# A change to a kernel

A Trainium2 kernel in raw Bass. Each change is traced through the code before it is run; then its result is given, and at the end why.

## The inputs

From the reference program:

~~~python
kernel_name = 'mk_recurrent_d2_jaxref_r4_9887a3'
~~~

The reference program's inputs, by name, type and shape:

~~~text
L0_attn_hidden_states: float32 [8, 1024, 256]
L0_attn_W_xz: float32 [256, 512]
L0_attn_W_dt: float32 [256, 256]
L0_attn_b_dt: float32 [256]
L0_attn_A_log: float32 [256, 16]
L0_attn_W_B: float32 [256, 16]
L0_attn_W_C: float32 [256, 16]
L0_attn_D_skip: float32 [256]
L0_attn_W_out: float32 [256, 256]
L0_attn_v_th: float32 [256]
L0_ffn_kernel: bfloat16 [256, 256]
L0_ffn_input_scale: float32 [1]
L0_ffn_kernel_scale: float32 [1]
L0_ffn_bias: bfloat16 [256]
L1_attn_Wq: float32 [128, 256]
L1_attn_bq: float32 [128]
L1_attn_Wk: float32 [128, 256]
L1_attn_bk: float32 [128]
L1_attn_Wv: float32 [128, 256]
L1_attn_bv: float32 [128]
L1_attn_Wa: float32 [1, 256]
L1_attn_ba: float32 [1]
L1_attn_Wb: float32 [1, 256]
L1_attn_bb: float32 [1]
L1_attn_Wg: float32 [128, 256]
L1_attn_bg: float32 [128]
L1_attn_Wo: float32 [256, 128]
L1_attn_bo: float32 [256]
L1_ffn_q_w: float32 [256, 256]
L1_ffn_q_b: float32 [256]
L1_ffn_k_w: float32 [256, 128]
L1_ffn_k_b: float32 [128]
L1_ffn_v_w: float32 [256, 128]
L1_ffn_v_b: float32 [128]
L1_ffn_o_w: float32 [256, 256]
L1_ffn_o_b: float32 [256]
L1_ffn_router_w: float32 [256, 8]
L1_ffn_router_b: float32 [8]
L1_ffn_w1: float32 [8, 256, 512]
L1_ffn_b1: float32 [8, 512]
L1_ffn_w2: float32 [8, 512, 256]
L1_ffn_b2: float32 [8, 256]
~~~

## The kernel

This version passes the check below. Parts that the changes do not touch are left out, as marked.

~~~python
from contextlib import ExitStack
import numpy as np
import concourse.bass as bass
from concourse import mybir
F32 = mybir.dt.float32
F32R = mybir.dt.float32r
BF16 = mybir.dt.bfloat16
I32 = mybir.dt.int32
U32 = mybir.dt.uint32
ALU = mybir.AluOpType
ACT = mybir.ActivationFunctionType
AX = mybir.AxisListType
B, T, D = 8, 1024, 256
N = B * T
P = 128
H = D // P
S = 16
TILE = 512
SUB = TILE // P
NT = N // TILE
NP = N // P
C = 128
NH, HD = 16, 8
E, FF = 8, 512
EPS = 1e-5
FP8_MAX_TIE = 464.0
LOG_A, LOG_G, BETA, EXP_G, NEG_EXP_G, TO_END_BETA, EXP_END = range(7)
NDEC = 7
SCRATCH = {
    "dec": ([P, NP, 7], "float32"),
    "xn0": ([N, D], "float32"), "x_t": ([H, P, N], "float32"), "z_t": ([H, P, N], "float32"),
    "dt_t": ([H, P, N], "float32"), "u_t": ([H, P, N], "float32"), "xq_t": ([H, P, N], "bfloat16"),
    "bc": ([2 * S, N], "float32"), "y_t": ([H, P, N], "float32"), "xmax": ([P, NP], "float32"),
    "x1": ([N, D], "float32"), "moments1": ([P, 2, NP], "float32"),
    "qd": ([N, C], "float32"), "kd": ([N, C], "float32"), "vd": ([N, C], "float32"),
    "ab": ([P, NP, 2], "float32"), "gate_t": ([C, N], "float32"),
# ... lines 37 to 43 stand in the diff
    def __init__(self, sem, per):
        self.sem, self.per, self.base, self.n = sem, per, 0, 0
    def begin(self, i):
        self.base, self.n = i * self.per, 0
    def end(self):
        assert self.n == self.per, (self.n, self.per)
    def link(self, eng, ins):
        self.mark(ins)
        self.wait(eng)
    def mark(self, ins):
        self.n += 1
        ins.then_inc(self.sem, 1)
    def wait(self, eng):
        eng.wait_ge(self.sem, self.base + self.n)
def pairs(eng, count):
    with eng.Fori(0, count // 2) as turn:
        for par in range(2):
            yield turn * 2 + par, par
def one_ahead(eng, step, count=NT):
    with eng.Fori(0, count // 2 - 1) as turn:
        for par in range(2):
            step(turn * 2 + par, par, True)
    step(count - 2, 0, True)
    step(count - 1, 1, False)
def well_ahead(eng, step, count=NT):
    with eng.Fori(0, count // 2 - 2) as turn:
# ... lines 70 to 73 left out
class Memory:
# ... lines 75 to 77 left out
    def settle(self, eng):
        eng.sem_inc(self.settled, 1)
    def sb(self, name, shape, dt=F32):
        return self.ctx.enter_context(self.nc.sbuf_tensor(f"{self.phase}_{name}", shape, dt))
    def ps(self, name, shape, dt=F32):
        return self.ctx.enter_context(self.nc.psum_tensor(f"{self.phase}_{name}", shape, dt))
    def sem(self, name):
        return self.nc.alloc_semaphore(name=f"{self.phase}_{name}")
# ... lines 86 to 89 left out
def spread(ap, n):
    return ap.rearrange("(a n) -> a n", a=1).to_broadcast([P, n])
# ... lines 92 to 96 left out
def ssm_inputs(nc, A):
    with ExitStack() as ctx:
        m = Memory(nc, ctx, "si")
        two = range(2)
        wxz, wdt, wbc = m.sb("wxz", [P, H, 2 * D]), m.sb("wdt", [P, H, D]), m.sb("wbc", [P, H, 2 * S])
        bdt, sin, rsin = m.sb("bdt", [P, H]), m.sb("sin", [P, 1]), m.sb("rsin", [P, 1])
        ident = m.sb("ident", [P, P])
        x, xn = ([m.sb(f"{n}{k}", [P, SUB, D]) for k in two] for n in ("x", "xn"))
# ... lines 105 to 143 left out
        with nc.Block() as block:
            @block.sync
            def _(sp):
                def load(i, par):
                    sp.dma_start(x[par][:], x_in[i, :, :, :]).then_inc(x_loaded[par], 16)
                def store(i, par, ready, name, buf, sems):
                    sp.wait_ge(ready, i + 1)
                    m.settle(sp)
                    sp.dma_start(tile(name, i), buf[par][:]).then_inc(sems[par], 16)
                def rows_out(i, par, then_load):
                    sp.wait_ge(xn_ready, i + 1)
                    m.settle(sp)
# ... lines 156 to 158 left out
                def step(i, par):
# ... lines 160 to 164 left out
                    m.settle(sp)
# ... lines 166 to 189 left out
            def _(pool):
# ... lines 191 to 193 left out
                def deviation(i):
                    pool.wait_ge(var_ready, i + 1)
                    pool.wait_ge(xn_ready, i)
                    m.settle(pool)
# ... lines 198 to 212 left out
            def _(dve):
                def variance(i, par):
# ... lines 215 to 218 left out
                    m.settle(dve)
# ... lines 220 to 272 left out
                dve.reciprocal(rsin[:], sin[:]).then_inc(rsin_ready, 1)
# ... lines 274 to 310 left out
            def _(pe):
# ... lines 312 to 324 left out
                def step(i, par):
# ... lines 326 to 337 left out
                    for h in range(H):
                        last = project(psZ[:, h, :], [wxz[:, k, D + h * P:D + (h + 1) * P] for k in range(H)], xnT)
# ... lines 340 to 351 left out
def ssm_scan(nc, A):
# ... lines 353 to 358 left out
    with ExitStack() as ctx:
        m = Memory(nc, ctx, "sc")
        two, three = range(2), range(3)
# ... lines 362 to 394 left out
        with nc.Block() as block:
            @block.sync
            def _(sp):
# ... lines 398 to 407 left out
                def c_load(b, n):
                    row = A["bc"].rearrange("r (b a t) -> b r a t", a=1, t=T)[b, S + n, :, :]
                    sp.dma_start(c_row[n % ROWS][:], row.to_broadcast([P, T])).then_inc(c_loaded[n % ROWS], 16)
                def row_load(b, d):
                    row = A["bc"].rearrange("r (b a t) -> b r a t", a=1, t=T)[b, MIXED[d], :, :]
                    sp.dma_start(b_row[d % 2][:], row.to_broadcast([P, T])).then_inc(row_loaded[d % 2], 16)
                def store(b, h):
                    sp.wait_ge(y_ready, b * H + (h + 1))
                    m.settle(sp)
                    sp.dma_start(unit("y_t", b, h), y[h][:]).then_inc(y_st, 16)
                def batch(b, k, place):
                    for n in range(S):
# ... lines 420 to 427 left out
                        if n + ROWS < S or place < 3:
                            sp.wait_ge(prod_ready, done)
                            m.settle(sp)
# ... lines 431 to 466 left out
            def _(act):
                def turned(b, k, h):
# ... lines 469 to 477 left out
                def batch(b, k, place):
                    for n in range(S):
                        for h in two:
# ... lines 481 to 484 left out
                            if own in (TURN + 2, TURN + 3) and place < 3:
                                turned(b + 1, 1 - k, own - (TURN + 2))
# ... lines 487 to 501 left out
                turned(0, 0, 0)
# ... lines 503 to 505 left out
                turned(0, 0, 1)
# ... lines 507 to 609 left out
def ssm_output(nc, A):
    with ExitStack() as ctx:
        m = Memory(nc, ctx, "so")
        wout, kern, kq = m.sb("wout", [P, H, D]), m.sb("kern", [P, H, D], BF16), m.sb("kq", [P, H, D], BF16)
        kv, ke, kr = m.sb("kv", [P, H, D]), m.sb("ke", [P, H, D]), m.sb("kr", [P, H, D])
        vth, vbias = m.sb("vth", [P, H]), m.sb("vbias", [P, H])
        bias = m.sb("bias", [P, D], BF16)
        scales, rscale, both = m.sb("scales", [P, 2]), m.sb("rscale", [P, 2]), m.sb("both", [P, 1])
        xmax, per_tok, bad = m.sb("xmax", [P, NP]), m.sb("per_tok", [P, NP]), m.sb("bad", [P, NP])
        two, SETS = range(2), 4
        y, z, xq = ([m.sb(f"{n}{k}", [P, H, TILE], t) for k in range(SETS)] for n, t in (("y", F32), ("z", F32), ("xq", BF16)))
        x, xn = ([m.sb(f"{n}{k}", [P, SUB, D]) for k in two] for n in ("x", "xn"))
        spike, open_, a = ([m.sb(f"{n}{k}", [P, H, TILE]) for k in two] for n in ("spike", "open", "a"))
        ysp, zsp = m.sb("ysp", [P, H, TILE]), m.sb("zsp", [P, H, TILE])
        g1, grec = ([m.sb(f"{n}{k}", [P, SUB, D], BF16) for k in two] for n in ("g1_", "grec"))
        g0, gs, gden, g = (m.sb(n, [P, SUB, D], BF16) for n in ("g0", "gs", "gden", "g"))
        glog, sg = m.sb("glog", [P, SUB, D]), m.sb("sg", [P, SUB, D])
        s, x1 = ([m.sb(f"{n}{k}", [P, SUB, D]) for k in two] for n in ("s", "x1"))
        psO, psG = ([m.ps(f"{n}{k}", [P, SUB, D]) for k in two] for n in ("psO", "psG"))
# ... lines 629 to 638 left out
        def rows(name, i):
# ... lines 640 to 652 left out
        with nc.Block() as block:
            @block.sync
            def _(sp):
# ... lines 656 to 658 left out
                sp.dma_start(bias[:], spread(A["bias"], D)).then_inc(weights, 16)
# ... lines 660 to 666 left out
                def load_x(i, par):
                    sp.dma_start(x[par][:], rows("x", i)).then_inc(x_loaded[par], 16)
                    sp.dma_start(xn[par][:], rows("xn0", i)).then_inc(x_loaded[par], 16)
                def store(i, par):
                    sp.wait_ge(x1_ready, i + 1)
                    m.settle(sp)
                    sp.dma_start(rows("x1", i), x1[par][:]).then_inc(x1_st[par], 16)
                def step(i, k):
# ... lines 675 to 678 left out
                    if not known(i) or i + SETS < NT:
                        sp.wait_ge(a_ready, i + 1)
                        sp.wait_ge(g_psum, i + 1)
                        m.settle(sp)
# ... lines 683 to 756 left out
            def _(dve):
# ... lines 758 to 760 left out
                own.link(dve, dve.reciprocal(rscale[:], scales[:]))
# ... lines 762 to 839 left out
        self.sem, self.names, self.at = sem, names, 0
# ... lines 841 to 848 left out
def over_chunks(ap, n=SUB):
    return ap.rearrange("p (a d) -> p a d", a=1).to_broadcast([P, n, ap.shape[-1]])
def delta_inputs(nc, A):
    WIDE = 2 * C + 2
    with ExitStack() as ctx:
        m = Memory(nc, ctx, "di")
        two = range(2)
# ... lines 856 to 861 left out
        x, xn = ([m.sb(f"{n}{k}", [P, SUB, D]) for k in two] for n in ("x", "xn"))
# ... lines 863 to 877 left out
        turned, x_head, x_rest = m.sem("turned"), m.sem("x_head"), m.sem("x_rest")
# ... lines 879 to 881 left out
        PART_DMAS, WEIGHTS = 2 * (NH // 4), 14
        def rows(name, i):
# ... lines 884 to 902 left out
        with nc.Block() as block:
            @block.sync
            def _(sp):
                def load(i, par):
                    sp.dma_start(x[par][:], rows("x1", i)).then_inc(loaded[par], 16)
                def step(i, par, b):
                    if has(i, 3):
                        sp.wait_ge(xn_ready, SUB * i + 2 * SUB)
                        m.settle(sp)
                        load(i + 3, 1 - par)
                    sp.wait_ge(f_ready, 3 * i + 1)
                    m.settle(sp)
                    sp.dma_start(A["gate_t"].rearrange("c (i t) -> i c t", t=TILE)[i, :, :], gate[par][:]).then_inc(gate_st[par], 16)
                    sp.wait_ge(tok_ready, SUB * i + SUB)
                    m.settle(sp)
                    sp.dma_start(rows("qd", i), tok[par][:, :, 0, 0:C]).then_inc(tok_st[par], 16)
                    sp.dma_start(rows("vd", i), tok[par][:, :, 1, 0:C]).then_inc(tok_st[par], 16)
                    sp.dma_start(rows("vf", i), tok[par][:, :, 1, C:2 * C]).then_inc(tok_st[par], 16)
# ... lines 921 to 923 left out
                    m.settle(sp)
                    for n, name in enumerate(("qs", "ks")):
                        for j in range(NH // 4):
# ... lines 927 to 929 left out
                    m.settle(sp)
                    sp.dma_start(rows("kd", i), khat[par][:]).then_inc(khat_st[par], 16)
# ... lines 932 to 949 left out
                m.settle(sp)
# ... lines 951 to 955 left out
                for sems, n in ((tok_st, 4), (khat_st, 1), (gate_st, 1), (part_st, PART_DMAS)):
                    for k in two:
                        sp.wait_ge(sems[k], 16 * n * NT // 2)
                        m.settle(sp)
            @block.gpsimd
            def _(pool):
# ... lines 962 to 964 left out
                def deviation(i):
                    pool.wait_ge(var_ready, SUB * i + SUB)
                    later(pool, xn_ready, SUB * i)
                    m.settle(pool)
# ... lines 969 to 971 left out
                def norm(i):
# ... lines 973 to 976 left out
                    m.settle(pool)
# ... lines 978 to 989 left out
            def _(act):
# ... lines 991 to 995 left out
                def head(i, par):
                    act.wait_ge(turned, i + 1)
# ... lines 998 to 1008 left out
                def step(i, par, b):
# ... lines 1010 to 1014 left out
                    act.activation(qk[:, 0, :], psF[1][:], ACT.Identity, bias=fqs[:, 0:1], scale=float(HD) ** -0.5).then_inc(f_ready, 1)
# ... lines 1016 to 1026 left out
            def _(pe):
                pe.wait_ge(ident_made, 2)
                def turn(i, par):
# ... lines 1030 to 1034 left out
                    last.then_inc(turned, 1)
# ... lines 1036 to 1066 left out
            def _(dve):
                dve.memset(wraw[:, :, 1, 2 * C:WIDE], 0.0).then_inc(padded, 1)
                dve.memset(btok[:, 1, 2 * C:WIDE], 0.0).then_inc(padded, 1)
                def variance(i, par):
# ... lines 1071 to 1075 left out
                    m.settle(dve)
                    for s in range(SUB):
                        dve.bn_aggr(mv[:, s, :], stats[:, s, :]).then_inc(var_ready, 1)
                def normalise(i, par):
                    dve.wait_ge(rstd_ready, i + 1)
                    later(dve, turned, i - 1)
# ... lines 1082 to 1117 left out
                dve.tensor_scalar(fqs[:], fqb[:], float(HD) ** -0.5, None, ALU.mult).then_inc(fqs_ready, 1)
# ... lines 1119 to 1125 left out
def delta_invert(nc, A):
    with ExitStack() as ctx:
# ... lines 1128 to 1133 left out
        mag, soft, la, be = (m.sb(n, [P, NP]) for n in ("mag", "soft", "la", "be"))
# ... lines 1135 to 1137 left out
        two = range(2)
# ... lines 1139 to 1168 left out
        def stored(eng, sem, t, per=1):
            if not isinstance(t, int) or t:
                eng.wait_ge(sem, t * (16 * per))
        def rows(name, i):
# ... lines 1173 to 1175 left out
        with nc.Block() as block:
            @block.sync
            def _(sp):
                sp.dma_start(ab[:], A["ab"]).then_inc(ab_in, 16)
                def load(t):
                    for par in two:
                        last_turn(pe_f[par], sp, t, "qgT")
                        m.settle(sp)
                        i = t * 2 + par
                        sp.dma_start(kd[par][:], rows("kd", i)).then_inc(loaded[par], 16)
                        sp.dma_start(qd[par][:], rows("qd", i)).then_inc(loaded[par], 16)
                def front_out(t):
                    for par in two:
                        for at, stage, name, buf in ((dve_f, "kt", "kt", kt), (act_f, "qt", "qt", qt), (pool_f, "dm", "dm", dm),
                                                     (act_f, "qgt", "qgt", qgt)):
                            at[par].wait(sp, t, stage)
                            m.settle(sp)
                            sp.dma_start(mats(name, t * 2 + par), buf[par][:]).then_inc(front_st[par], 16)
                def inverse_out(t):
                    for par in two:
                        dve_d[par].wait(sp, t, "y2")
                        m.settle(sp)
# ... lines 1198 to 1213 left out
            def _(pool):
# ... lines 1215 to 1240 left out
                m.settle(pool)
# ... lines 1242 to 1338 left out
            def _(pe):
# ... lines 1340 to 1348 left out
                def turned(dst, src):
# ... lines 1350 to 1352 left out
                def turned_k(t):
                    for par in two:
# ... lines 1355 to 1357 left out
                        pe_f[par].done(turned(psF[par], kd[par]), "kT")
                def turned_q(t):
                    for par in two:
                        dve_f[par].wait(pe, t, "kt")
                        pe_f[par].done(turned(psF[par], qd[par]), "qT")
# ... lines 1363 to 1372 left out
                def turned_qg(t):
                    for par in two:
                        act_f[par].wait(pe, t, "qg")
                        dve_f[par].wait(pe, t, "nf")
                        pe_f[par].done(turned(psF[par], qg[par]), "qgT")
                def turned_n(t):
                    for par in two:
                        act_f[par].wait(pe, t, "qgt")
                        pe_f[par].done(turned(psF[par], nf[par]), "nT")
                def level(t, l):
                    cur = (l + 1) % 2
                    for par in two:
# ... lines 1385 to 1387 left out
                        pe_d[par].done(turned(ps[par][1], X[par][cur]), f"xt{l}")
# ... lines 1389 to 1445 left out
            def _(dve):
# ... lines 1447 to 1455 left out
                dve.reciprocal(dec[:, :, BETA], be[:]).then_inc(pre_dve, 1)
# ... lines 1457 to 1543 left out
def delta_chunks(nc, A):
# ... lines 1545 to 1547 left out
    with ExitStack() as ctx:
        m = Memory(nc, ctx, "dc")
        W = [P, SUB, P]
        dec, wo, bo = m.sb("dec", [P, NP, NDEC]), m.sb("wo", [P, D]), m.sb("bo", [P, D])
# ... lines 1552 to 1556 left out
        out = [m.sb(f"out{k}", [P, SUB, D]) for k in range(2)]
        psK, psW, psWT, psA, psS, psO = (m.ps(n, W) for n in ("psK", "psW", "psWT", "psA", "psS", "psO"))
        psOut = m.ps("psOut", [P, SUB, D])
# ... lines 1560 to 1566 left out
        def before(at, eng, turn, q, name, steps=1):
# ... lines 1568 to 1578 left out
        def place(name, c, g):
            if name == "gate":
                return A["gate_t"].rearrange("f (b c t) -> c f b t", b=B, t=P)[c, :, g * SUB:(g + 1) * SUB, :]
            if name in ("kd", "vd", "s1"):
                return A[name].rearrange("(b c p) d -> c p b d", b=B, p=P)[c, :, g * SUB:(g + 1) * SUB, :]
            return A[name].rearrange("(b c) p d -> c p b d", b=B)[c, :, g * SUB:(g + 1) * SUB, :]
        with nc.Block() as block:
            @block.sync
            def _(sp):
                sp.dma_start(dec[:], A["dec"]).then_inc(weights, 16)
                sp.dma_start(wo[:], A["w_o"]).then_inc(weights, 16)
                sp.dma_start(bo[:], spread(A["b_o"], D)).then_inc(weights, 16)
                with sp.Fori(0, TURNS) as turn:
                    for q in range(Q):
                        dve_at[q].wait_before(sp, turn)
                        m.settle(sp)
                        pe_at[q].wait_before(sp, turn)
                        m.settle(sp)
                        for n in names:
                            sp.dma_start(buf[n][q][:], place(n, turn * 2 + q // G, q % G)).then_inc(loaded[q], 16)
                for q in range(Q):
                    sp.wait_ge(out_st[q], 16 * TURNS)
                    m.settle(sp)
            @block.gpsimd
            def _(pool):
                for t_ in state + stateT:
                    pool.memset(t_[:], 0.0).then_inc(zeroed, 1)
                with pool.Fori(0, TURNS) as turn:
                    for q in range(Q):
                        dve_at[q].wait(pool, turn, "out")
                        m.settle(pool)
                        pool.dma_start(place("s1", turn * 2 + q // G, q % G), out[q % 2][:]).then_inc(out_st[q], 16)
# ... lines 1611 to 1719 left out
def attention(nc, A):
    QUAD = 4
    ROWS = 3 * HD
    GROUP = P // 2
    MAXROW = GROUP - 2
    NQ = NH // QUAD
# ... lines 1726 to 1742 left out
    with ExitStack() as ctx:
# ... lines 1744 to 1746 left out
        vraw = [m.sb(f"vraw{j}", [P, KC, QUAD * HD]) for j in range(NQ)]
# ... lines 1748 to 1770 left out
        with nc.Block() as block:
            @block.sync
            def _(sp):
                def load(b, j):
                    for name, buf, both, one in (("qs", q4, 0, 2 * HD), ("ks", k4, HD, 0)):
                        src = A[name][b, j, :, :, :].rearrange("k (r h) t -> h (k r) t", h=QUAD)
                        for h in range(QUAD):
                            sp.dma_start(rows_of(buf[j], h, both, 2 * HD).bitcast(F32), src[h, :, :]).then_inc(loaded[j], 16)
                            sp.dma_start(rows_of(buf[j], h, one, HD).bitcast(F32), src[h, 0:HD, :]).then_inc(loaded[j], 16)
                    src = A["vf"].rearrange("(b c p) n -> b p c n", b=B, p=P)[b, :, :, j * QUAD * HD:(j + 1) * QUAD * HD]
                    sp.dma_start(vraw[j][:], src).then_inc(loaded[j], 16)
                def maxima_rows(u, j, b):
                    sp.wait_ge(act_done, u * NE + (turn_entry + 2 - NE) if not isinstance(u, int) or u else 1)
                    m.settle(sp)
# ... lines 1785 to 1787 left out
                def store(u, j, b, half):
                    sp.wait_ge(sums_ready, u * NHALF + (half + 2))
                    m.settle(sp)
                    for h in range(QUAD):
                        dst = A["ao"].rearrange("h q (b s t) -> b h s q t", b=B, t=TILE)[b, j * QUAD + h, half, :, :]
                        sp.dma_start(dst, sums[half][32 * h:32 * h + 2 * HD, :]).then_inc(sums_st[half], 16)
                for j in range(NQ):
                    sp.wait_ge(ready_made, 2 * j + 3)
                    m.settle(sp)
# ... lines 1797 to 1816 left out
                for half in range(NHALF):
                    sp.wait_ge(sums_st[half], UNITS * QUAD * 16 + 16)
                    m.settle(sp)
            @block.gpsimd
            def _(pool):
# ... lines 1822 to 1826 left out
                for j in range(NQ):
                    pool.memset(v4[j][:], 0.0).then_inc(v_ready, 1)
                    pool.wait_ge(v_ready, 2 * j + 1)
                    pool.memset(v4[j][:, :, :, HD:2 * HD], 1.0).then_inc(v_ready, 1)
                    pool.wait_ge(v_ready, 2 * j + 2)
                def spread_values(b, j):
                    pool.wait_ge(loaded[j], b * 16 * LOADS + 16 * LOADS)
                    m.settle(pool)
                    pool.tensor_copy(v4[j][:, :, :, 0:HD], vraw[j][:].rearrange("p c (h r) -> p c h r", r=HD)).then_inc(v_ready, 1)
# ... lines 1836 to 1847 left out
            def _(pe):
# ... lines 1849 to 1883 left out
                def values(u, j, g):
                    half, c = g // KC, g % KC
                    pe.wait_ge(act_done, u * NE + (at_slot[4 * g + 3] + 2))
                    if c == 0:
                        pe.wait_ge(sums_ready, u * NHALF + (half + 1))
                    if g == 0:
                        pe.wait_ge(v_ready, u + (2 * NQ + 1))
                    for n, h in enumerate(KEYED):
                        last = pe.matmul(psV[32 * h:32 * h + 32, :], v4[j][:, c, h, :], probs[:, slot(j, at_slot[4 * g + n]), :],
                                         start=(c == 0), stop=(c == KC - 1))
                    last.then_inc(summed, 1)
# ... lines 1895 to 1922 left out
                def sequence(b, final):
                    for j in range(NQ):
                        u = b * NQ + j
                        last_unit = final and j == NQ - 1
                        for s, at, over in steps():
# ... lines 1928 to 1934 left out
                            if s % 2:
                                values(u, j, s // 2 - 1)
# ... lines 1937 to 1939 left out
            def _(act):
# ... lines 1941 to 1943 left out
                def turned(u, e):
# ... lines 1945 to 1957 left out
                def sequence(b, final):
                    for j in range(NQ):
                        u = b * NQ + j
                        for e in range(OPEN, NE):
                            if e == MIDDLE:
                                collect(u, 0)
                            if e == turn_entry:
                                turned(u, e)
# ... lines 1966 to 1994 left out
                    top_at.done(dve.tensor_copy(split2[:, 0, :, :].bitcast(F32R), top[j % 2][:]), "head")
                    top_at.wait(dve, u, "head")
                    top_at.done(dve.tensor_tensor(split2[:, 1, :, :], top[j % 2][:], split2[:, 0, :, :], ALU.subtract), "rest")
                def unit(u, j):
                    for t in range(MT):
                        maximum(u, j, t)
                    minus_max(u, j)
                dve.wait_ge(ready_made, 2 * NQ + 2)
                for u in range(UNITS):
                    unit(u, u % NQ)
FT = FF // P
TILES = 2 * N // TILE + E - 1
CB, NB = T // P, T // TILE
def products(pe, out, parts, start, stop):
    for n, (a, b) in enumerate(parts):
        last = pe.matmul(out, a, b, start=start and n == 0, stop=stop and n == len(parts) - 1)
    return last
def route(nc, A, K):
    with ExitStack() as ctx:
        m = Memory(nc, ctx, "er")
        two = range(2)
        wo, rw, rb = m.sb("wo", [P, D]), m.sb("rw", [P, H, E]), m.sb("rb", [P, E])
        ob, b1 = m.sb("ob", [P, H]), m.sb("b1", [P, E, FT])
        ident, before, ones = m.sb("ident", [P, P]), m.sb("before", [P, P]), m.sb("ones", [P, P])
        number, tilenum = m.sb("number", [P, E]), m.sb("tilenum", [P, TILES])
        resets = m.sb("resets", [P, E, CB])
# ... lines 2021 to 2027 stand in the diff
        top = m.sb("top", [P, NP, E])
        index, indexf = m.sb("index", R, U32), m.sb("indexf", R)
        mx, total, norm = m.sb("mx", [P, CB]), m.sb("total", [P, CB]), m.sb("norm", [P, NP])
        chunk, upto = m.sb("chunk", [P, E, CB]), m.sb("upto", [P, E, CB])
        spot = m.sb("spot", [P, 2, CB])
        first, taken = m.sb("first", [P, E]), m.sb("taken", [P, E])
        count, tiles_of, until = m.sb("count", [P, E], I32), m.sb("tiles_of", [P, E]), m.sb("until", [P, E])
        allone = m.sb("allone", [P, E])
        passed, behind = m.sb("passed", [P, TILES, E]), m.sb("behind", [P, TILES, E])
        which, start = m.sb("which", [P, TILES]), m.sb("start", [P, TILES])
        psT, psW = [m.ps(f"psT{k}", [P, SUB, P]) for k in two], [m.ps(f"psW{k}", [P, FF]) for k in two]
        psL, psB, psA = [m.ps(f"psL{k}", [P, TILE]) for k in two], m.ps("psB", [P, TILE]), m.ps("psA", [P, 4, P])
        weights, late, consts = m.sem("weights"), m.sem("late"), m.sem("consts")
# ... lines 2041 to 2051 stand in the diff
        sums = psB[:, 0:E * FT].rearrange("p (e f) -> p e f", f=FT)
        logits = [psL[k][:, 0:CB * E].rearrange("p (c e) -> p c e", e=E) for k in two]
        rank = [psA[:, 3, k * CB * E:(k + 1) * CB * E] for k in two]
        def flat(ap):
            return ap.rearrange("p a b -> p (a b)")
        def per_chunk(ap):
            return ap.rearrange("p (c a) -> p c a", a=1).to_broadcast(R)
        def per_expert(ap, n=CB):
            return ap.rearrange("p (a e) -> p a e", a=1).to_broadcast([P, n, E])
# ... lines 2061 to 2083 stand in the diff
            def _(pool):
                identity(nc, pool, ident, consts)
                pool.memset(ones[:], 1.0).then_inc(consts, 1)
                pool.wait_ge(consts, 3)
                pool.affine_select(out=before[:], in_=ones[:], compare_op=ALU.is_gt, fill=0.0, base=0,
                                   pattern=[[1, P]], channel_multiplier=-1).then_inc(consts, 1)
                pool.iota(number[:], pattern=[[1, E]], base=0, channel_multiplier=0,
                          allow_small_or_imprecise_dtypes=True).then_inc(consts, 1)
                pool.iota(tilenum[:], pattern=[[1, TILES]], base=0, channel_multiplier=0,
                          allow_small_or_imprecise_dtypes=True).then_inc(consts, 1)
                pool.memset(resets[:], 1.0).then_inc(consts, 1)
                pool.memset(allone[:], 1.0).then_inc(consts, 1)
                pool.wait_ge(consts, 8)
                pool.memset(resets[:, :, 0:1], 0.0).then_inc(consts, 1)
                pool.iota(first[:], pattern=[[N, E]], base=0, channel_multiplier=0,
                          allow_small_or_imprecise_dtypes=True).then_inc(consts, 1)
                pool.memset(rows[:, :, P:P + 4], 0.0).then_inc(named, 1)
                pool.wait_ge(named, 1)
                pool.iota(rows[:, :, P:P + 1].rearrange("p c a -> p (c a)"), pattern=[[P, NP]], base=1, channel_multiplier=1,
                          allow_small_or_imprecise_dtypes=True).then_inc(named, 1)
                pool.wait_ge(named, 2)
                for b in range(B):
                    pool.wait_ge(spots_ready, b + 1)
                    pool.wait_ge(rows_ready, (b + 1) * NB)
                    m.settle(pool)
                    for c in range(b * CB, (b + 1) * CB):
                        for k in two:
                            pool.indirect_dma_start(
                                out=A["xs"], out_offset=bass.IndirectOffsetOnAxis(ap=K.spot[:, k, c:c + 1], axis=0),
                                in_=rows[:, c, :], in_offset=None).then_inc(scattered, 16)
                pool.wait_ge(scattered, 2 * NP * 16)
            @block.scalar
            def _(act):
                def tile(i):
                    act.wait_ge(turned, i + 1)
                    act.activation(rows[:, i * SUB:(i + 1) * SUB, 0:P], psT[i % 2][:], ACT.Copy).then_inc(rows_ready, 1)
                def fold(e):
                    act.wait_ge(folded, e + 1)
                    act.activation(K.w1[0][:, e, :], psW[e % 2][:], ACT.Copy).then_inc(head1, 1)
                    act.wait_ge(raw_loaded[e % 2], 32 * (e // 2 + 1))
                    act.activation(flat(K.w2[0][:, e, :, :]), flat(raw2[e % 2][:]), ACT.Copy).then_inc(head2, 1)
# ... lines 2125 to 2140 left out
            def _(pe):
# ... lines 2142 to 2153 left out
                def tile(i):
                    b, t = i // NB, i % NB
                    pe.wait_ge(aon_ready, i + 1)
                    if i >= 2:
                        pe.wait_ge(rows_ready, i - 1)
                    if t == 0 and b >= 2:
                        pe.wait_ge(lg_made, b - 1)
                    for s in range(SUB):
                        pe.transpose(psT[i % 2][:, s, :], aon[i % 2][:, s * P:(s + 1) * P], ident[:])
                    for s in range(SUB):
                        last = pe.matmul(logits[b % 2][:, t * SUB + s, :], aon[i % 2][:, s * P:(s + 1) * P], wr[:], start=True, stop=True)
                    last.then_inc(turned, 1)
                def fold(e):
                    pe.wait_ge(raw_loaded[e % 2], 32 * (e // 2 + 1))
                    if e >= 2:
                        pe.wait_ge(rest1, e - 1)
                    for h in range(H):
                        last = pe.matmul(psW[e % 2][:], foT[:, h, :], raw1[e % 2][:, h, :], start=(h == 0), stop=(h == H - 1))
                    for f in range(FT):
                        for h in range(H):
                            last = pe.matmul(sums[:, e, f:f + 1], raw1[e % 2][:, h, f * P:(f + 1) * P], ob[:, h:h + 1],
                                             start=(h == 0), stop=(h == H - 1))
                    last.then_inc(folded, 1)
                def ranks(b):
                    pe.wait_ge(mask_ready, b + 1)
                    pe.matmul(rank[0], before[:], flat(mask[:]), start=True, stop=True)
                    pe.matmul(rank[1], ones[:], flat(mask[:]), start=True, stop=True).then_inc(ranked, 1)
                pe.wait_ge(act_wr, 1)
                pe.wait_ge(bias_made, 1)
                for b in range(B):
                    tile(b * NB)
                    tile(b * NB + 1)
                    fold(b)
                    if b:
                        ranks(b - 1)
                ranks(B - 1)
            @block.vector
            def _(dve):
# ... lines 2192 to 2197 stand in the diff
                for h in range(H):
                    dve.tensor_scalar(obw[:, h, :], ones[:], ob[:, h:h + 1], None, ALU.mult).then_inc(obw_made, 1)
                dve.wait_ge(act_wr, 1)
                dve.tensor_tensor(bias[:], psA[:, 2, E:2 * E], rb[:], ALU.add).then_inc(bias_made, 1)
# ... lines 2202 to 2213 stand in the diff
                    dve.wait_ge(head2, e + 1)
                    dve.tensor_tensor(flat(K.w2[1][:, e, :, :]), flat(raw2[e % 2][:]),
                                      flat(K.w2[0][:, e, :, :]).bitcast(F32), ALU.subtract).then_inc(rest2, 1)
                def choose(b):
                    cs = slice(b * CB, (b + 1) * CB)
                    dve.wait_ge(turned, (b + 1) * NB)
                    dve.wait_ge(bias_made, 1)
                    dve.tensor_tensor(lg[:], logits[b % 2], per_expert(bias[:]), ALU.add).then_inc(lg_made, 1)
                    dve.wait_ge(lg_made, b + 1)
                    then(dve.tensor_reduce(mx[:], lg[:], AX.X, ALU.max))
                    dve.tensor_tensor(lg[:], lg[:], per_chunk(mx[:]), ALU.subtract).then_inc(sub_ready, 1)
                    dve.wait_ge(ex_ready, b + 1)
                    then(dve.tensor_reduce(total[:], ex[:], AX.X, ALU.add))
                    then(dve.reciprocal(total[:], total[:]))
                    then(dve.tensor_tensor(lg[:], ex[:], per_chunk(total[:]), ALU.mult))
                    for c in range(CB):
                        step.mark(dve.max(top[:, b * CB + c, :], lg[:, c, :]))
                    step.wait(dve)
                    for c in range(CB):
                        step.mark(dve.max_index(index[:, c, :], top[:, b * CB + c, :], lg[:, c, :]))
                    step.wait(dve)
                    then(dve.tensor_copy(indexf[:], index[:]))
                    chosen = lambda k: indexf[:, :, k:k + 1].to_broadcast(R)
                    step.mark(dve.tensor_tensor(pick0[:], per_expert(number[:]), chosen(0), ALU.is_equal))
                    then(dve.tensor_tensor(pick1[:], per_expert(number[:]), chosen(1), ALU.is_equal))
                    dve.tensor_tensor(mask[:], pick0[:], pick1[:], ALU.add).then_inc(mask_ready, 1)
                    step.mark(dve.tensor_copy(rows[:, cs, P + 1:P + 2], indexf[:, :, 0:1]))
# ... lines 2241 to 2266 left out
                dve.wait_ge(folded, E)
                dve.tensor_tensor(K.b1[:], psB[:, 0:E * FT], flat(b1[:]), ALU.add).then_inc(biased, 1)
                then(dve.tensor_scalar(taken[:], number[:], float(N), None, ALU.mult))
# ... lines 2270 to 2275 left out
                then(dve.tensor_tensor(passed[:], tilenum[:].rearrange("p (i a) -> p i a", a=1).to_broadcast([P, TILES, E]),
# ... lines 2277 to 2281 left out
                then(dve.scalar_tensor_tensor(out=start[:], in0=which[:], scalar=float(N // TILE), in1=start[:],
# ... lines 2283 to 2288 left out
                then(dve.reciprocal(norm[:], norm[:]))
# ... lines 2290 to 2292 left out
def compute(nc, A, K):
    with ExitStack() as ctx:
        m = Memory(nc, ctx, "ex")
        two = range(2)
        x, y = [m.sb(f"x{k}", [P, SUB, P + 4]) for k in two], [m.sb(f"y{k}", [P, SUB, D]) for k in two]
# ... lines 2298 to 2305 left out
        psY = [m.ps(f"psY{k}", [P, 2, D]) for k in two]
        made = m.sem("made")
        x_loaded, y_st = [m.sem(f"x_loaded{k}") for k in two], [m.sem(f"y_st{k}") for k in two]
        turned, x_head, x_rest = m.sem("turned"), m.sem("x_head"), m.sem("x_rest")
# ... lines 2310 to 2327 left out
        with nc.Block() as block:
            @block.sync
            def _(sp):
                def load(i, par):
                    later(sp, turned, i - 1)
                    later(sp, named, i - 1)
                    m.settle(sp)
# ... lines 2335 to 2344 left out
            def _(pool):
                def store(i, par):
                    pool.wait_ge(slot_ready, i + 1)
                    for half in two:
                        pool.wait_ge(y_ready, 2 * i + half + 1)
                        m.settle(pool)
# ... lines 2351 to 2355 left out
                for k in two:
                    pool.iota(spare[k][:], pattern=[[P, SUB]], base=1 + 2 * N + k * TILE, channel_multiplier=1,
# ... lines 2358 to 2362 left out
            def _(act):
                def expert(i):
                    return act.value_load(K.tile_expert[0:1, bass.ds(i, 1)], min_val=0, max_val=E - 1)
                def turn_head(i, par):
                    act.wait_ge(turned, i + 1)
# ... lines 2368 to 2387 left out
            def _(pe):
                pe.wait_ge(made, 2)
                def turn(i, par):
# ... lines 2391 to 2394 left out
                    last.then_inc(turned, 1)
# ... lines 2396 to 2427 left out
            def _(dve):
# ... lines 2429 to 2441 left out
                def place(i, par):
# ... lines 2443 to 2448 left out
                    dve.tensor_scalar(pad[:, 1, :], first, K.tile_name[:, bass.ds(i, 1)], float(N),
# ... lines 2450 to 2462 left out
                def collect(i, par):
                    e = expert(i)
                    for half in two:
                        dve.wait_ge(out_psum, 2 * i + half + 1)
                        bias = K.b2[:, bass.ds(e, 1), :].to_broadcast([P, 2, D])
# ... lines 2468 to 2481 left out
def combine(nc, A, K):
    BUFS = 3
    with ExitStack() as ctx:
        m = Memory(nc, ctx, "ec")
        two, bufs = range(2), range(BUFS)
        y = [m.sb(f"y{k}", [P, 2, SUB, D]) for k in bufs]
        x1, s1 = ([m.sb(f"{n}{k}", [P, SUB, D]) for k in bufs] for n in ("x1", "s1"))
        known, shift = m.sb("known", [P, 2, NP]), m.sb("shift", [P, NP])
        xn, gin, th, res = ([m.sb(f"{n}{k}", [P, SUB, D]) for k in two] for n in ("xn", "gin", "th", "res"))
        part = m.sb("part", [P, SUB, D])
# ... lines 2492 to 2496 left out
        def rows(ap, i):
            return ap.rearrange("(i s p) d -> i p s d", p=P, s=SUB)[i, :, :, :]
        with nc.Block() as block:
            @block.sync
            def _(sp):
                def load(i):
                    k = i % BUFS
                    sp.dma_start(x1[k][:], rows(A["x1"], i)).then_inc(x_loaded[k], 16)
                    for j in two:
                        of_j = A["ys"][1 + j * N:1 + (j + 1) * N, :]
                        sp.dma_start(y[k][:, j, :, :], rows(of_j, i)).then_inc(y_loaded[k], 16)
                    sp.dma_start(s1[k][:], rows(A["s1"], i)).then_inc(s_loaded[k], 16)
# ... lines 2509 to 2511 left out
                for i in range(NT):
                    sp.wait_ge(res_ready, i + 1)
                    m.settle(sp)
                    sp.dma_start(rows(A["out"], i), res[i % 2][:]).then_inc(out_st[i % 2], 16)
# ... lines 2516 to 2540 left out
            def _(dve):
# ... lines 2542 to 2558 left out
                def gated(i):
# ... lines 2560 to 2567 left out
                    dve.scalar_tensor_tensor(out=res[i % 2][:], in0=res[i % 2][:], scalar=0.5, in1=s1[k][:],
# ... lines 2569 to 2580 left out
class Cleared:
    def __init__(self, m, A):
        self.rows, self.zeros, self.made, self.stored = A["xs"], m.sb("zeros", [P, SUB, A["xs"].shape[1]]), m.sem("zeros_made"), m.sem("cleared")
        self.count = A["xs"].shape[0] // TILE
        self.per = self.count // ((B - 1) * (NH // 4))
        assert self.per * (B - 1) * (NH // 4) == self.count
    def make(self, eng):
        eng.memset(self.zeros[:], 0.0).then_inc(self.made, 1)
    def store(self, sp, u):
        for k in range(self.per):
            dst = self.rows.rearrange("(i s p) d -> i p s d", s=SUB, p=P)[u * self.per + k, :, :, :]
# ... lines 2592 to 2594 left out
class Kept:
    def __init__(self, nc, ctx, outer):
        self.share = Memory(nc, outer, "el").sb("share", [P, 2, NP])
        m = Memory(nc, ctx, "ek")
        two = range(2)
        self.w1 = [m.sb(f"w1{part}", [P, E, FF], F32R) for part in two]
        self.w2 = [m.sb(f"w2{part}", [P, E, FT, D], F32R) for part in two]
        self.b1, self.b2 = m.sb("b1", [P, E * FT]), m.sb("b2", [P, E, D])
# ... lines 2603 to 2613 left out
def build(nc, A, phases=None):
# ... lines 2615 to 2618 left out
def _layout(inputs):
# ... lines 2620 to 2623 left out
    keys = np.arange(P).reshape(NH // 4, 4, HD).transpose(0, 2, 1).reshape(-1)
    used = np.arange(2 * P).reshape(NH, 2 * HD)[:, :HD].reshape(-1)[keys]
    laid = dict(
        x=ssm("hidden_states").reshape(N, D), w_xz=ssm("W_xz"), w_dt=ssm("W_dt"), b_dt=ssm("b_dt"),
# ... lines 2628 to 2637 left out
def kernel(**inputs):
# ... lines 2639 to 2641 left out
    arrays, A = {}, {}
    for name, value in _layout(inputs).items():
        arrays[f"in_{name}"] = value
        A[name] = nc.dram_tensor(f"in_{name}", value.shape, mybir.dt.from_np(value.dtype), kind="ExternalInput").ap()
    kinds = {"float32": F32, "bfloat16": BF16}
    for name, (shape, dtype) in SCRATCH.items():
        A[name] = nc.dram_tensor(f"scratch_{name}", shape, kinds[dtype]).ap()
    A["out"] = nc.dram_tensor("out_dram", (N, D), F32, kind="ExternalOutput").ap()
    build(nc, A)
    r = run_bass_kernel_spmd(nc, [arrays], core_ids=[0])
    return r.results[0]["out_dram"].reshape(B, T, D)
~~~

## The check

Each version is built for the chip and then run in the instruction-level simulator with its race detector on. The run must end, and the outputs must be finite and agree with the reference within bounds. A version can fail by a data race, a semaphore race, a deadlock, NaN or inf, wrong values, a read of memory that it has not written, or a refusal by the build. The simulator fills memory that was never written with NaN and refuses most reads of bytes that still belong to an earlier tile. The race detector takes semaphore waits and drains, with what follows from them, as order. Queue order serves between TensorE's matmuls and transposes, except in the row-tile case below; on another engine it does not order a compute instruction's write after an earlier compute instruction's read, whatever the distance. It also counts as data races, when nothing orders them, two engines on one PSUM bank and 32-partition quadrant, reads included; two matmuls from different row tiles of one tiling mode into one bank and quadrant; and two Pool instructions in which different Q7 cores both read or both write the same 16 partitions, the cores being counted from each operand's start partition. A wait on an engine's compute instruction covers its earlier compute instructions. Most reads of SBUF or PSUM bytes last written under another tensor's name are refused, padding included.

## Change 1, to the kernel above

~~~diff
--- before.py
+++ after.py
@@ -37,7 +37,7 @@
     "qs": ([B, NH // 4, 2, 32, T], "float32"), "ks": ([B, NH // 4, 2, 32, T], "float32"), "vf": ([N, P], "float32"),
     "inv": ([NP, P, P], "float32"), "dm": ([NP, P, P], "float32"), "kt": ([NP, P, P], "float32"),
     "qt": ([NP, P, P], "float32"), "qgt": ([NP, P, P], "float32"),
-    "s1": ([N, D], "float32"), "ao": ([NH, 2 * HD, N], "float32"),
+    "s1": ([N, D], "float32"), "ao": ([NH, 2 * HD, N], "float32"), "inv_sum": ([NH, N], "float32"),
     "xs": ([(NT * E + 12) * TILE, P + 4], "float32"), "ys": ([1 + 3 * N + 2 * TILE, D], "float32"),
 }
 class Chain:
@@ -2021,7 +2021,10 @@
         foT, obw, wr, bias = m.sb("foT", [P, H, P]), m.sb("obw", [P, H, P]), m.sb("wr", [P, E]), m.sb("bias", [P, E])
         raw1, raw2 = [m.sb(f"raw1{k}", [P, H, FF]) for k in two], [m.sb(f"raw2{k}", [P, FT, D]) for k in two]
         ao = [m.sb(f"ao{k}", [P, 2, TILE]) for k in two]
-        rs, aon = [m.sb(f"rs{k}", [P, TILE]) for k in two], [m.sb(f"aon{k}", [P, TILE]) for k in two]
+        aon = [m.sb(f"aon{k}", [P, TILE]) for k in two]
+        PARTS, AHEAD = 4, NT // 4
+        SPAN = NH * N // P // PARTS
+        sums_in, inverse = m.sb("sums_in", [P, PARTS, SPAN]), m.sb("inverse", [P, PARTS, SPAN])
         rows = m.sb("rows", [P, NP, P + 4])
         R = [P, CB, E]
         lg, ex, pick0, pick1, mask, place = (m.sb(n, R) for n in ("lg", "ex", "pick0", "pick1", "mask", "place"))
@@ -2041,11 +2044,15 @@
         ao_loaded, raw_loaded = [m.sem(f"ao_loaded{k}") for k in two], [m.sem(f"raw_loaded{k}") for k in two]
         pe_fo, act_fo, pe_wr, act_wr = m.sem("pe_fo"), m.sem("act_fo"), m.sem("pe_wr"), m.sem("act_wr")
         obw_made, bias_made, lg_made = m.sem("obw_made"), m.sem("bias_made"), m.sem("lg_made")
-        rs_ready, aon_ready, turned, rows_ready = m.sem("rs"), m.sem("aon"), m.sem("turned"), m.sem("rows")
+        aon_ready, turned, rows_ready = m.sem("aon"), m.sem("turned"), m.sem("rows")
         folded, head1, head2, rest1, rest2 = (m.sem(n) for n in ("folded", "head1", "head2", "rest1", "rest2"))
         biased, ex_ready, own, ranked = m.sem("biased"), m.sem("ex_ready"), m.sem("own"), m.sem("ranked")
         sub_ready, mask_ready, spots_ready = m.sem("sub"), m.sem("mask_ready"), m.sem("spots")
         scattered, named = m.sem("scattered"), m.sem("named")
+        sums_loaded, inverse_ready, inverse_st = m.sem("sums_loaded"), m.sem("inverse"), m.sem("inverse_st")
+        sums_of = A["ao"][:, HD, :].rearrange("h (g p c) -> g h p c", g=PARTS, c=SPAN)
+        inverse_of = A["inv_sum"].rearrange("h (g p c) -> g h p c", g=PARTS, c=SPAN)
+        inverse_rows = A["inv_sum"].rearrange("h (i a t) -> i h a t", a=1, t=TILE)
         ao_in = A["ao"].rearrange("h (k r) (i t) -> i k h r t", k=2, t=TILE)
         w1_in = A["w1"].rearrange("e (h p) f -> e p h f", p=P)
         w2_in = A["w2"].rearrange("e (f p) d -> e p f d", p=P)
@@ -2061,23 +2068,40 @@
         with nc.Block() as block:
             @block.sync
             def _(sp):
+                def values(i):
+                    sp.dma_start(ao[i % 2][:, 0, :], ao_in[i, 0, :, :, :]).then_inc(ao_loaded[i % 2], 16)
+                def inverses(i):
+                    sp.wait_ge(inverse_st, 16 * (i // AHEAD + 1))
+                    sp.dma_start(ao[i % 2][:, 1, :], inverse_rows[i, :, :, :].to_broadcast([NH, HD, TILE])).then_inc(ao_loaded[i % 2], 16)
+                def weights_of(e):
+                    if e >= 2:
+                        sp.wait_ge(folded, e - 1)
+                        sp.wait_ge(rest2, e - 1)
+                        m.settle(sp)
+                    sp.dma_start(raw1[e % 2][:], w1_in[e, :, :, :]).then_inc(raw_loaded[e % 2], 16)
+                    sp.dma_start(raw2[e % 2][:], w2_in[e, :, :, :]).then_inc(raw_loaded[e % 2], 16)
+                for g in range(PARTS):
+                    sp.dma_start(sums_in[:, g, :], sums_of[g, :, :, :]).then_inc(sums_loaded, 16)
                 for dst, src in ((wo[:], A["fo"][0:P, :]), (rw[:], halves(A["rw"])), (rb[:], spread(A["rb"], E)),
                                  (ob[:], column(A["fob"])), (b1[:], A["b1"].rearrange("e (f p) -> p e f", p=P))):
                     sp.dma_start(dst, src).then_inc(weights, 16)
-                for i in range(NT):
-                    if i >= 2:
-                        sp.wait_ge(aon_ready, i - 1)
-                        m.settle(sp)
-                    for k in two:
-                        sp.dma_start(ao[i % 2][:, k, :], ao_in[i, k, :, :, :]).then_inc(ao_loaded[i % 2], 16)
+                values(0)
+                values(1)
+                for g in range(PARTS):
+                    sp.wait_ge(inverse_ready, g + 1)
+                    m.settle(sp)
+                    sp.dma_start(inverse_of[g, :, :, :], inverse[:, g, :]).then_inc(inverse_st, 16)
+                    if g == 0:
+                        weights_of(0)
+                inverses(0)
+                inverses(1)
+                for i in range(2, NT):
+                    sp.wait_ge(aon_ready, i - 1)
+                    m.settle(sp)
+                    values(i)
+                    inverses(i)
                     if i % 2 == 0:
-                        e = i // 2
-                        if e >= 2:
-                            sp.wait_ge(folded, e - 1)
-                            sp.wait_ge(rest2, e - 1)
-                            m.settle(sp)
-                        sp.dma_start(raw1[e % 2][:], w1_in[e, :, :, :]).then_inc(raw_loaded[e % 2], 16)
-                        sp.dma_start(raw2[e % 2][:], w2_in[e, :, :, :]).then_inc(raw_loaded[e % 2], 16)
+                        weights_of(i // 2)
                 sp.dma_start(flat(K.b2[:]), spread(A["b2"].rearrange("e d -> (e d)"), E * D)).then_inc(late, 16)
                 sp.wait_ge(late, 16)
             @block.gpsimd
@@ -2192,6 +2216,9 @@
                 step = Chain(own, 0)
                 def then(ins):
                     step.link(dve, ins)
+                dve.wait_ge(sums_loaded, 16 * PARTS)
+                for g in range(PARTS):
+                    dve.reciprocal(inverse[:, g, :], sums_in[:, g, :]).then_inc(inverse_ready, 1)
                 dve.wait_ge(weights, 80)
                 dve.wait_ge(consts, 10)
                 dve.wait_ge(named, 2)
@@ -2202,12 +2229,8 @@
                 def tile(i):
                     dve.wait_ge(ao_loaded[i % 2], 32 * (i // 2 + 1))
                     if i >= 2:
-                        dve.wait_ge(aon_ready, i - 1)
-                    dve.reciprocal(rs[i % 2][:], ao[i % 2][:, 1, :]).then_inc(rs_ready, 1)
-                    dve.wait_ge(rs_ready, i + 1)
-                    if i >= 2:
                         dve.wait_ge(turned, i - 1)
-                    dve.tensor_tensor(aon[i % 2][:], ao[i % 2][:, 0, :], rs[i % 2][:], ALU.mult).then_inc(aon_ready, 1)
+                    dve.tensor_tensor(aon[i % 2][:], ao[i % 2][:, 0, :], ao[i % 2][:, 1, :], ALU.mult).then_inc(aon_ready, 1)
                 def fold(e):
                     dve.wait_ge(head1, e + 1)
                     dve.tensor_tensor(K.w1[1][:, e, :], psW[e % 2][:], K.w1[0][:, e, :].bitcast(F32), ALU.subtract).then_inc(rest1, 1)
~~~

### Trace

1. Hunks in order.
- SCRATCH gains the DRAM tensor `inv_sum`, [16, 8192] float32.
- `route` drops `rs`; it adds `PARTS` = 4, `AHEAD` = 16 // 4 = 4, `SPAN` = 16·8192 // 128 // 4 = 256, and SBUF `sums_in`, `inverse`, each [128, 4, 256].
- Semaphore `rs_ready` goes; `sums_loaded`, `inverse_ready`, `inverse_st` come, with views `sums_of`, `inverse_of`, `inverse_rows`.
- The sync queue gains `values`, `inverses`, `weights_of`, four loads into `sums_in`, four stores to `inv_sum`, and a tile loop from i = 2. It touches `ao`, `raw1`, `raw2`, `ao_loaded`, `raw_loaded`, `inverse_st`.
- VectorE gains four `reciprocal` instructions at its start.
- VectorE `tile` loses the reciprocal, the `aon_ready` wait and the `rs_ready` wait; the product reads `ao[i % 2][:, 1, :]`.

2. Shapes and space. In `"h (g p c) -> g h p c"` with g = 4 and c = 256, p = 8192 / 1024 = 8. `sums_of[g]` is [16, 8, 256], which is 128 rows of 256, the size of `sums_in[:, g, :]`. Partition 8h + p holds head h, tokens g·2048 + p·256 onward. `inverse_of` uses the same pattern, so each inverse returns to its own head and token. Part g covers tokens 2048g to 2048g + 2047, that is tiles 4g to 4g + 3, matching `i // AHEAD`. SBUF grows by 8 KiB and loses 4 KiB per partition; the total cannot be formed from the printed lines.

3. Values. Is row `HD` the sum? `v4[j][:, :, :, HD:2 * HD]` is set to 1.0, so rows 8 to 15 of each head in `ao` all carry the sum, and row 8 stands for them. `inverse_rows[i]` is [16, 1, 512], broadcast to [16, 8, 512], giving partition 8h + r, the layout of `ao_in[i, 0]`. The outer dimension is 16 and the source repeats, which is legal for a source. The product equals the old one. The reciprocal is a VectorE fp32 SBUF operation on bytes the loads write first.

4. `sums_loaded`. Four DMAs add 16 each and `dve.wait_ge(sums_loaded, 16 * PARTS)` asks for 64, the full count, so only all four landings meet it. The four reciprocals write disjoint parts of `inverse` and increment `inverse_ready` to 1, 2, 3, 4. `sp.wait_ge(inverse_ready, g + 1)` stands before store g; one engine increments by 1 and a wait on an engine's compute instruction covers its earlier compute instructions. This pair is sound. The next VectorE neighbours write `obw` and `bias`, which the reciprocals never touch.

5. `inverse_st`, the increments. The loop issues `sp.dma_start(inverse_of[g, :, :, :], inverse[:, g, :]).then_inc(inverse_st, 16)` for g = 0, 1, 2, 3. Between them stand only `sp.wait_ge(inverse_ready, g + 1)`, `m.settle(sp)` and, after g = 0, `weights_of(0)`, which has no wait for e = 0. `settle` is `eng.sem_inc(self.settled, 1)`, not a wait on a DMA. No wait on `inverse_st` appears in the loop, so all four stores can be in flight together on one semaphore, which climbs from 0 to 64.

6. `inverse_st`, the waits. `sp.wait_ge(inverse_st, 16 * (i // AHEAD + 1))` asks for 16 at i = 0 to 3, 32 at i = 4 to 7, 48 at i = 8 to 11 and 64 at i = 12 to 15. `inverses(0)` comes directly after the fourth store is issued. Does 16 mean store 0 has landed? The Trainium skill, DMA: Bandwidth & Descriptors, states that each of up to 16 engines posts its own +1, that completion is not first-in first-out per issuing engine, and that with two DMAs in flight on one semaphore a later one's early completions can fill the count. Each store here has an outer dimension of 128 against 16, so it spreads over 16 engines. Four engines that finish their shares of all four stores give 16 while twelve shares of store 0 are still open. The wait for 16 can be met by different increments: a semaphore race. It lies in the program's structure, since nothing orders stores 1 to 3 after that wait.

7. What follows from it. The DMA in `inverses(0)` reads `inv_sum` tokens 0 to 511, written by store 0. Without a sound wait this read is not ordered after the write, a data race on DRAM, but it comes after the wait in step 6. The waits for 32 and 48 are partial counts too; only 64, from i = 12, is a full count.

8. `ao_loaded`. Each tile still adds 32 to `ao_loaded[i % 2]`: 16 from `values`, 16 from `inverses`. Tiles 0 and 1 bring both semaphores to 32, and `32 * (i // 2 + 1)` gives 32 for them, 64 at i = 2 and 256 at i = 15, after eight tiles of odd parity. Can tile i's loads fill tile i − 2's count? `sp.wait_ge(aon_ready, i - 1)` needs tile i − 2's product, which follows its wait, and the same line orders the overwrite of `ao[i % 2]` after that product's reads.

9. Removed VectorE waits. `dve.wait_ge(aon_ready, i - 1)` guarded `rs`, which is gone. The write to `aon[i % 2]` stays behind `dve.wait_ge(turned, i - 1)`, whose increment follows TensorE's `pe.wait_ge(aon_ready, i + 1)` for tile i − 2, so both the earlier write and TensorE's reads are covered.

10. Weights. `weights_of(0)` runs at g = 0; the loop calls it at i = 2, 4, …, 14 for e = 1 to 7. All eight experts load, with `raw_loaded[e % 2]` at 32·(e // 2 + 1) as before. For e = 2 at i = 4, `folded` ≥ 1 and `rest2` ≥ 1 guard the reuse of slot 0, the same waits in the same place.

11. Deadlock. The reciprocals need only `sums_loaded`, whose loads are the first on the sync queue and wait on nothing. The stores need only the reciprocals. `inverse_st` reaches 64, so every threshold is met. From i = 2 the sync order matches the old loop apart from those waits. The VectorE driver loop is left out. No cycle appears in the printed lines.

12. Weighing. Shapes, values, counts and progress close. The new DMA forms show no operand that a printed rule forbids. The open fault is `sp.wait_ge(inverse_st, 16 * (i // AHEAD + 1))` at i = 0, asking for 16 with four stores outstanding. It is present on every schedule as a matter of ordering and is met before the unordered read of `inv_sum` that depends on it. The forecast is a failure by a semaphore race on `inverse_st`, with a data race on `inv_sum` as the second possibility.

Verdict before the run: it fails with a semaphore race (chance of passing: 8 in 100).

### Result

The version failed with a semaphore race.

~~~text
SemaphoreRace: SP (I-31803) waits for semaphore $136 er_inverse_st >= 16, which can be met by SP (I-31790) (incremented it to 16) and also by SP (I-31801) (incremented it to 64): on hardware the wait may pass after either.
~~~

## Trying a fix

Step 6 of the trace found this fault: SP's wait for `er_inverse_st >= 16`, semaphore $136, is met by I-31790 at 16 or by I-31801 at 64, the fourth store. Each part needs its own semaphore, so 16 means one whole store, and `AHEAD` keeps its meaning.

~~~diff
--- before.py
+++ after.py
@@ -2050,5 +2050,6 @@
         sub_ready, mask_ready, spots_ready = m.sem("sub"), m.sem("mask_ready"), m.sem("spots")
         scattered, named = m.sem("scattered"), m.sem("named")
-        sums_loaded, inverse_ready, inverse_st = m.sem("sums_loaded"), m.sem("inverse"), m.sem("inverse_st")
+        sums_loaded, inverse_ready = m.sem("sums_loaded"), m.sem("inverse")
+        inverse_st = [m.sem(f"inverse_st{g}") for g in range(PARTS)]
         sums_of = A["ao"][:, HD, :].rearrange("h (g p c) -> g h p c", g=PARTS, c=SPAN)
         inverse_of = A["inv_sum"].rearrange("h (g p c) -> g h p c", g=PARTS, c=SPAN)
@@ -2072,5 +2073,5 @@
                     sp.dma_start(ao[i % 2][:, 0, :], ao_in[i, 0, :, :, :]).then_inc(ao_loaded[i % 2], 16)
                 def inverses(i):
-                    sp.wait_ge(inverse_st, 16 * (i // AHEAD + 1))
+                    sp.wait_ge(inverse_st[i // AHEAD], 16)
                     sp.dma_start(ao[i % 2][:, 1, :], inverse_rows[i, :, :, :].to_broadcast([NH, HD, TILE])).then_inc(ao_loaded[i % 2], 16)
                 def weights_of(e):
@@ -2091,5 +2092,5 @@
                     sp.wait_ge(inverse_ready, g + 1)
                     m.settle(sp)
-                    sp.dma_start(inverse_of[g, :, :, :], inverse[:, g, :]).then_inc(inverse_st, 16)
+                    sp.dma_start(inverse_of[g, :, :, :], inverse[:, g, :]).then_inc(inverse_st[g], 16)
                     if g == 0:
                         weights_of(0)
~~~

Each of the four semaphores gets 16 once, from store g alone, and tiles 4g to 4g + 3 wait for that full count before they read part g of `inv_sum`. That also orders the DRAM read after its write. No wait is left that two stores can meet. The new risk is three more semaphores, with the total hidden in left-out lines, and a later fault that the first one hid; the other counts printed for this phase close. Chance of passing: 88 in 100.

The patched version passed the check.

The patched version passed, which confirms that the shared count was the fault; it was not run on a chip. The patch cures it: each wait is now the full count of one store. It gives up no overlap and spends three more semaphores. "Each part needs its own semaphore" is too strong: one wait for 64 on the shared semaphore would also order the reads.

## Why change 1 failed

The deciding rule is in the Trainium skill, DMA: Bandwidth & Descriptors: each DMA engine posts its own increment, and only the full count shows that the data landed. Before the change VectorE took each reciprocal in SBUF, so there was no store to `inv_sum` to wait for. On a chip `inverses(0)` could have read `inv_sum` before store 0 had landed (not run).

The trace in hindsight. Step 6 decided it, on step 5's reading that no wait on `inverse_st` stands between the four stores. Step 3's claim that rows 8 to 15 of `ao` carry the sum rested partly on left-out lines of `attention`; steps 2 and 11 declared their gaps, the space total and the VectorE driver loop. The patched version changes only the `inverse_st` lines, so in the build and the simulator its pass settles space, the new DMA forms, values and progress. The waits for 32 and 48 were not reported; the patch removes them too.

To carry over. When a change lets several DMAs increment one semaphore and waits for a partial sum, check whether they can be in flight together. If so, of that semaphore's counts only the full total shows that any given one has landed, unless what the waiting engine has already waited for shows it; to wait for one part alone while the others are in flight, giving that part its own semaphore serves.
